# A change to a kernel

A Trainium2 kernel in raw Bass. Each change is traced through the code before it is run; then its result is given, and at the end why.

## The inputs

The reference program's inputs, by name, type and shape:

~~~text
x: float32 [12500, 128]
src: int32 [412500]
dst: int32 [412500]
edge_attr_64: float32 [412500, 64]
edge_weight: float32 [412500]
L0_gnn_W_msg_w: float32 [128, 192]
L0_gnn_W_msg_b: float32 [128]
L0_gnn_W_msg2_w: float32 [128, 128]
L0_gnn_W_msg2_b: float32 [128]
L0_gnn_W_apply_w: float32 [128, 256]
L0_gnn_W_apply_b: float32 [128]
L1_gnn_W_self: float32 [128, 128]
L1_gnn_b_self: float32 [128]
L1_gnn_W_nb: float32 [128, 128]
L1_gnn_b_nb: float32 [128]
L1_gnn_gamma: float32 [128]
L1_gnn_beta: float32 [128]
~~~

## The kernel

This version passes the check below. Parts that the changes do not touch are left out, as marked.

~~~python
import concourse.bass as bass
from concourse import mybir
from contextlib import ExitStack
F32 = mybir.dt.float32
BF16 = mybir.dt.bfloat16
I32 = mybir.dt.int32
ALU = mybir.AluOpType
ACT = mybir.ActivationFunctionType
AX = mybir.AxisListType
ds = bass.ds
P = 128
N = 12500
E = 412500
DE = 64
G = 4
T = -(-E // (P * G)) * G
EP = T * P
NG = T // G
NBODY = NG // 8
NPOOL = -(-NG // 8)
NTF, NREST = divmod(N, P)
NBATCH = -(-(N + P) // (P * G))
NT = NBATCH * G
NP = NT * P
LEN = EP // P
PARTS = 8
BIG = 3.4028234e38
LN_EPS = 1e-5
NORM_EPS = 1e-9
FILLS = -(-T // 512)
WS = ["wn", "wa1", "w2", "wa2", "wself", "wnb"]
BS = ["b_msg", "b2", "b_apply", "b_self", "b_nb", "gamma", "beta"]
def gnn(nc, x, edge_t, src_ring, dst_halo, dst_tiles, tile_base, weight_flat, mats, we, rows, out):
    p_table = nc.dram_tensor("p_table", (NP, P), F32, kind="Internal").ap()
    h_table = nc.dram_tensor("h_table", (NP, P), F32, kind="Internal").ap()
    ht_rows = nc.dram_tensor("ht_rows", (NBATCH * P, G * P), F32, kind="Internal").ap()
    self_rows = nc.dram_tensor("self_rows", (NP, P), F32, kind="Internal").ap()
    coef_flat = [nc.dram_tensor(n, (EP,), F32, kind="Internal").ap() for n in ("inv_flat", "alpha_flat")]
    with ExitStack() as ctx:
        def sb(name, shape, dt=F32):
            return ctx.enter_context(nc.sbuf_tensor(name, shape, dt))
        def sem(name):
            return ctx.enter_context(nc.semaphore(name))
        acc = sb("acc", [P, NP])
        xq = sb("xq", [P, NT, P])
# ... lines 46 to 59 left out
        onec = sb("onec", [P, 1])
        zeroc = sb("zeroc", [P, 1])
        eps = sb("eps", [P, 1])
        stat6 = sb("stat6", [P, NT, 6])
        mean = sb("mean", [P, NT])
        var = sb("var", [P, NT])
        sc_a = sb("sc_a", [P, NT])
        sc_b = sb("sc_b", [P, NT])
        keep = sb("keep", [P, 4])
# ... lines 69 to 72 left out
        def bias_rows(n):
            return bias3[:, bias_at[n]:bias_at[n] + 1, :].to_broadcast([P, G, P])
        def over4(n):
            return brow[:, BS.index(n):BS.index(n) + 1, :].to_broadcast([P, G, P])
        def four(ap):
            return ap.rearrange("p (t f) -> p t f", f=P)
        def flat(ap):
            return ap.rearrange("p t f -> p (t f)")
        def tiles(ap):
            return [ap[:, t * P:(t + 1) * P] for t in range(G)]
        def batch(c):
            return ds(c * (G * P), G * P)
        def q_rows(c):
            return xq[:, ds(c * G, G), :]
        def q_tile(c, t):
            return flat(xq[:, ds(c * G + t, 1), :])
        def u_tile(c, t):
            return acc[:, ds(c * (G * P) + t * P, P)]
        def of_tile(arr, c, t):
            return arr[:, ds(c * G + t, 1)]
        def scan_arrays(room):
            halo = room[:, 0:LEN + 2].bitcast(I32)
            eq = room[:, 3 * LEN + 2:3 * LEN + 2 + (LEN + 2) // 2].bitcast(BF16)[:, 0:LEN + 1]
            return halo, room[:, 0:LEN], room[:, LEN + 2:2 * LEN + 2], room[:, 2 * LEN + 2:3 * LEN + 2], eq
        cnt_arrays = scan_arrays(acc)
        soft_arrays = scan_arrays(flat(xq[:, :, :]))
        place = [work[:, 512 * n:512 * n + 512] for n in range(10)]
        stage = four(work[:, 10 * 512:])
        wgt = work[:, 10 * 512:10 * 512 + LEN]
        ef_ring, m1t_sb, m2_sb = work[0:DE, 0:2048], place[6:8], place[8:10]
        ring4 = [rows_ring[:, 4 * n:4 * n + 4, :] for n in range(6)]
        normed0, ht0, p_out = ring4[0:2], [flat(r) for r in ring4[2:4]], [flat(r) for r in ring4[4:6]]
        rest, split = flat(rows_ring[:, 24:28, :]), flat(rows_ring[:, 28:30, :]).bitcast(BF16)
        ht_in, sums_in, h2_out = place[4], place[2:4], place[6:10]
        h2_in, h2t, self_out = place[8:10], place[0:2], place[4:6]
        squares, self_in, fin = place[6:8] + place[2:4], place[4:6] + place[8:10], place[0:2]
        banks = [ctx.enter_context(nc.psum_tensor(f"bank{i}", [P, G * P], F32)) for i in range(8)]
        ps_z, ps_m1t, ps_m2, ps_agg = banks[0:2], banks[2:4], banks[4:6], banks[6:8]
        ps_nb = banks[2:6]
        names = """weights_loaded counts_in_loaded soft_in_loaded tile_arrays_loaded pad_zeroed constants_made
            vector_order pool_order pool_turns vector_turns
            bias_ready var0_ready root0_ready normed0_ready normed0_turned ht0_ready p_in_psum p_ready
            ends_ready ends_turned ends_read carry_ready carry_turned carry_read
            less_max_ready exp_ready scalars_ready scalars_stored
            scalars_staged scalars_turned coef_filled sums_zeroed0 dloc_ready x_reloaded
            counts_made m1t_in_psum m1t_ready m2_in_psum m2_ready onehot0_ready sums0_in_psum sums0_added
            ht_loaded pre_in_psum pre_added x1_in_psum x1_added var1_ready root1_ready scale1_ready h2_ready sums_zeroed1
            h2_turned h2t_ready self_in_psum self_ready
            onehot1_ready sums1_in_psum sums1_added
            squares_ready norms_in_psum norm_root_ready nb_sums_copied nb_in_psum u_ready
            unit_arg_ready unit_root_ready var2_ready root2_ready centred_ready scaled_ready fin_ready""".split()
        S = {n: sem(n) for n in names}
        pair_names = "ht_stored p_stored h2_loaded self_stored out_stored edges_loaded idx0_loaded idx1_loaded"
        S2 = {n: [sem(f"{n}_{h}") for h in range(2)] for n in pair_names.split()}
        S2 |= {n: [sem(f"{n}_{h}") for h in range(4)] for n in ("h2_stored", "self_loaded")}
        s_x = [sem(f"x_loaded_{n}") for n in range(4)]
        s_rows = [[sem(f"rows{layer}_gathered_{k}") for k in range(8)] for layer in range(2)]
        s_idx = [S2["idx0_loaded"], S2["idx1_loaded"]]
        block = ctx.enter_context(nc.Block())
        def later(c, lag=1):
            return not isinstance(c, int) or c >= lag
        def each(eng, count, body):
            body(0)
            with eng.Fori(1, count) as c:
                body(c)
        def rounds(eng, body, slots, lag=0):
            for c in range(slots):
                body(c, c, 0)
            with eng.Fori(1, NBATCH // slots) as i:
                for h in range(slots):
                    body(slots * i + h, h, i)
            for c in range(NBATCH // slots * slots, NBATCH + lag):
                body(c, c % slots, c // slots)
        def pairs(eng, body, lag=0):
            rounds(eng, body, 2, lag)
        def used(slots, h):
            return (NBATCH - 1 - h) // slots + 1
        def has(c, lag=0):
            return not isinstance(c, int) or 0 <= c - lag < NBATCH
        def before(c, h, i):
            return c - 1, 1 - h, (i if h else i - 1)
        def bodies(eng, body, between=(), beside=None):
            between = dict(between)
            body(0)
            at = 1
            for stop in [*sorted(between), PRE]:
                if stop > at:
                    with eng.Fori(at, stop) as i:
                        body(i)
                at = stop
                if stop in between:
                    between[stop]()
            beside = beside or body
            beside(PRE)
            with eng.Fori(PRE + 1, PRE + NBATCH - 1) as i:
                beside(i)
            beside(PRE + NBATCH - 1)
            with eng.Fori(PRE + NBATCH, NBODY) as i:
                body(i)
            for i in range(NBODY, NPOOL + 1):
                body(i)
        def live(i, k, lag):
            return not isinstance(i, int) or 0 <= 8 * i + k - lag < NG
        class Order:
            def __init__(self, eng, s):
                self.eng, self.s, self.start, self.n = eng, s, 0, 0
            def link(self, ins):
                self.n += 1
                ins.then_inc(self.s, 1)
                self.eng.wait_ge(self.s, self.start + self.n)
            def rounds(self, body, slots):
                start = self.start + self.n
                def counted(c, h, i):
                    self.start, self.n = start + c, 0
                    body(c, h, i)
                    assert self.n == 1
                rounds(self.eng, counted, slots)
                self.start, self.n = start + NBATCH, 0
        CHUNKS1 = [range(0, 6), range(6, 12), range(12, 18), range(18, 23), range(23, NBATCH)]
        def columns(arr, chunk):
            return arr[:, chunk[0] * G:(chunk[-1] + 1) * G]
        STRIDE = 4
        at_step = [1 + STRIDE * (n + 1) for n in range(11)]
        PRE = at_step[-1] + 6
        parts = [0, 24, 48, 72, NTF]
        @block.sync
        def _(sp):
            def tiled(table, t0, t1):
                return table[t0 * P:t1 * P, :].rearrange("(t p) f -> p t f", p=P)
            def table_rows(table, c):
                return table[ds(c * (G * P), G * P), :].rearrange("(t p) f -> p t f", p=P)
            sp.dma_start(cnt_arrays[0], dst_halo).then_inc(S["counts_in_loaded"], 16)
            sp.dma_start(xq[:, 0:parts[1], :], tiled(x, 0, parts[1])).then_inc(s_x[0], 16)
            sp.dma_start(brow[:, :, :].rearrange("p k f -> p (k f)"), rows.partition_broadcast(P)).then_inc(S["weights_loaded"], 16)
            for n in range(1, 4):
                sp.dma_start(xq[:, parts[n]:parts[n + 1], :], tiled(x, parts[n], parts[n + 1])).then_inc(s_x[n], 16)
            sp.wait_ge(S["pad_zeroed"], 1)
            sp.dma_start(xq[0:NREST, NTF, :], x[NTF * P:N, :]).then_inc(s_x[3], 16)
            sp.dma_start(wmat[:, :, :], mats.rearrange("k p f -> p k f")).then_inc(S["weights_loaded"], 16)
            sp.dma_start(we_sb[:, :], we).then_inc(S["weights_loaded"], 16)
# ... lines 213 to 215 left out
            def store_p(c, h, i):
                if has(c):
                    sp.wait_ge(S["ht0_ready"], c + 1)
                    sp.dma_start(ht_rows[ds(c * P, P), :], ht0[h]).then_inc(S2["ht_stored"][h], 16)
                if has(c, 1):
                    c, h, i = before(c, h, i)
# ... lines 222 to 224 left out
            def store_scalars(n):
                sp.wait_ge(S["scalars_ready"], 1 + 2 * PARTS * n)
                tot = (cnt_arrays, soft_arrays)[n][3]
                sp.dma_start(coef_flat[n].rearrange("(p l) -> p l", p=P), tot).then_inc(S["scalars_stored"], 16)
# ... lines 229 to 233 left out
            def load_idx(layer, half, h, turn=None):
                for k in range(4) if turn is not None else ():
                    sp.wait_ge(s_rows[layer][4 * h + k], 64 * turn)
                sp.dma_start(idx[:, h, :], src_ring[ds(half, 1), :, :].rearrange("a p t -> (a p) t")).then_inc(s_idx[layer][h], 16)
# ... lines 238 to 264 left out
            def load_soft():
                sp.wait_ge(S["coef_filled"], FILLS)
                sp.dma_start(soft_arrays[0], dst_halo).then_inc(S["soft_in_loaded"], 16)
                sp.dma_start(wgt, weight_flat.rearrange("(p l) -> p l", p=P)).then_inc(S["soft_in_loaded"], 16)
# ... lines 269 to 293 left out
            def store_h2(c, h, i):
                sp.wait_ge(S["h2_ready"], c + 1)
                sp.dma_start(table_rows(h_table, c), four(h2_out[h])).then_inc(S2["h2_stored"][h], 16)
            rounds(sp, store_h2, 4)
            for h in range(4):
                sp.wait_ge(S2["h2_stored"][h], 16 * used(4, h))
            def beside1(c, h, i):
                if has(c):
                    if later(c, 2):
                        sp.wait_ge(S["h2_turned"], c - 1)
                    sp.dma_start(four(h2_in[h]), table_rows(h_table, c)).then_inc(S2["h2_loaded"][h], 16)
                if has(c, 2):
                    sp.wait_ge(S["self_ready"], c - 1)
                    sp.dma_start(table_rows(self_rows, c - 2), four(self_out[h])).then_inc(S2["self_stored"][h], 16)
                if later(c):
                    for half in range(2):
                        load_idx(1, 2 * c + half, half, c)
            pairs(sp, beside1, lag=2)
            with sp.Fori(NBATCH + 2, NPOOL) as i:
                for h in range(2):
                    load_idx(1, 2 * i + h, h, i)
            for h in range(2):
                sp.wait_ge(S2["self_stored"][h], 16 * used(2, h))
            def load_self(c, h, i):
                if later(c, 4):
                    sp.wait_ge(S["u_ready"], c - 3)
                sp.dma_start(four(self_in[h]), table_rows(self_rows, c)).then_inc(S2["self_loaded"][h], 16)
            rounds(sp, load_self, 4)
            def store_out(c, h, i):
                sp.wait_ge(S["fin_ready"], c + 1)
                if isinstance(c, int) and (c + 1) * G > NTF:
                    for t in range(c * G, NTF):
                        sp.dma_start(out[t * P:(t + 1) * P, :], four(fin[h])[:, t - c * G, :]).then_inc(S2["out_stored"][h], 16)
                    sp.dma_start(out[NTF * P:N, :], four(fin[h])[0:NREST, NTF - c * G, :]).then_inc(S2["out_stored"][h], 16)
                else:
                    sp.dma_start(table_rows(out, c), four(fin[h])).then_inc(S2["out_stored"][h], 16)
            pairs(sp, store_out)
            extra = NTF - NTF // G * G
            for h in range(2):
                sp.wait_ge(S2["out_stored"][h], 16 * (used(2, h) + (extra if (NBATCH - 1) % 2 == h else 0)))
        @block.gpsimd
        def _(pool):
            pool.memset(xq[:, NTF:NT, :], 0.0).then_inc(S["pad_zeroed"], 1)
            pool.memset(ident[:, :], 0.0).then_inc(S["pool_order"], 1)
            pool.iota(iota[:, :], [[1, P]], base=0, channel_multiplier=0,
                      allow_small_or_imprecise_dtypes=True).then_inc(S["constants_made"], 1)
            pool.memset(ones_b[:, :], 1.0).then_inc(S["constants_made"], 1)
            pool.memset(onec[:, :], 1.0).then_inc(S["constants_made"], 1)
            pool.memset(eps[:, :], LN_EPS).then_inc(S["constants_made"], 1)
            pool.memset(zeroc[:, :], 0.0).then_inc(S["constants_made"], 1)
            pool.wait_ge(S["pool_order"], 1)
            pool.affine_select(out=ident[:, :], in_=ident[:, :], compare_op=ALU.not_equal, fill=1.0,
                               base=0, pattern=[[-1, P]], channel_multiplier=1).then_inc(S["constants_made"], 1)
            def gather(layer, table, i):
                used = (S["m1t_in_psum"], S["sums1_in_psum"])[layer]
                for h in range(2):
                    pool.wait_ge(s_idx[layer][h], 16 * i + 16)
                    for k in range(4):
                        if later(i):
                            pool.wait_ge(used, 8 * i + 4 * h + k - 7)
                        if k == 0 or later(i):
                            pool.sem_inc(S["pool_turns"], 1)
                        if not live(i, 4 * h + k, 0):
                            break
                        for j in range(G):
                            pool.indirect_dma_start(
                                out=rows_ring[:, 16 * h + G * k + j, :], out_offset=None, in_=table[:, :],
                                in_offset=bass.IndirectOffsetOnAxis(ap=idx[:, h, G * k + j:G * k + j + 1], axis=0),
                            ).then_inc(s_rows[layer][4 * h + k], 16)
            pool.wait_ge(S["bias_ready"], 1)
            for h in range(2):
                pool.wait_ge(S2["p_stored"][h], 16 * used(2, h))
                pool.wait_ge(S2["ht_stored"][h], 16 * used(2, h))
            each(pool, NBODY, lambda i: gather(0, p_table, i))
            gather(0, p_table, NBODY)
            with pool.Fori(0, NBATCH) as c:
                pool.wait_ge(S["x1_in_psum"], c + 1)
                pool.sem_inc(S["pool_turns"], 1)
                pool.tensor_copy(acc[:, batch(c)], zeroc[:, :].to_broadcast([P, G * P])).then_inc(S["sums_zeroed1"], 1)
            for h in range(4):
                pool.wait_ge(S2["h2_stored"][h], 16 * used(4, h))
            each(pool, NBODY, lambda i: gather(1, h_table, i))
            gather(1, h_table, NBODY)
            with pool.Fori(0, NBATCH) as c:
                pool.wait_ge(S["centred_ready"], c + 1)
                pool.sem_inc(S["pool_turns"], 1)
                u4 = four(acc[:, batch(c)])
                pool.tensor_tensor(u4, u4, over4("gamma"), ALU.mult).then_inc(S["scaled_ready"], 1)
        @block.scalar
        def _(act):
            act.wait_ge(S["constants_made"], 6)
            act.wait_ge(S["var0_ready"], 1)
            act.activation(sc_a[:, :], var[:, :], ACT.Sqrt, bias=eps[:, :]).then_inc(S["root0_ready"], 1)
            def table_p(c, h, i):
                if has(c):
                    act.wait_ge(S["normed0_turned"], c + 1)
                    if later(c, 2):
                        act.wait_ge(S["p_in_psum"], c - 1)
                        act.wait_ge(S2["ht_stored"][h], 16 * i)
                    act.activation(ht0[h], ps_z[h][:, :], ACT.Relu).then_inc(S["ht0_ready"], 1)
                if has(c, 1):
                    c, h, i = before(c, h, i)
                    act.wait_ge(S["p_in_psum"], c + 1)
                    if later(c, 2):
                        act.wait_ge(S2["p_stored"][h], 16 * i)
                    act.activation(p_out[h], ps_m1t[h][:, :], ACT.Copy).then_inc(S["p_ready"], 1)
            pairs(act, table_p, lag=1)
            def fill(n):
                for q in range(FILLS):
                    act.wait_ge(S["scalars_turned"], n * FILLS + q + 1)
                    width = min(512, T - 512 * q)
                    act.activation(coef[:, 512 * q:512 * q + width], ps_m1t[q % 2][:, 0:width], ACT.Copy).then_inc(S["coef_filled"], 1)
            act.wait_ge(S["counts_made"], 1)
            at0, at1 = 2 * LEN + 2, 3 * LEN + 2
            for a, b_ in ((0, at0), (at1, NP)):
                act.activation(acc[:, a:b_], zeroc[:, :].to_broadcast([P, b_ - a]), ACT.Copy).then_inc(S["sums_zeroed0"], 1)
            act.wait_ge(S["dloc_ready"], 1)
            act.wait_ge(S["scalars_stored"], 16)
            act.activation(acc[:, at0:at1], zeroc[:, :].to_broadcast([P, at1 - at0]), ACT.Copy).then_inc(S["sums_zeroed0"], 1)
            fill(0)
            def layer0(i):
# ... lines 415 to 425 left out
                            act.wait_ge(S["sums0_in_psum"], g - 1)
                        act.activation(m2_sb[slot], ps_m2[slot][:, :], ACT.Relu).then_inc(S["m2_ready"], 1)
            def exponentials():
                act.wait_ge(S["less_max_ready"], PARTS)
                act.activation(wgt, wgt, ACT.Exp).then_inc(S["exp_ready"], 1)
            bodies(act, layer0, {at_step[4]: exponentials})
            def copy_sums(copied, read):
                def body(c, h, i):
                    if later(c, 2):
                        act.wait_ge(read, c - 1)
                    act.activation(sums_in[h], acc[:, batch(c)], ACT.Copy).then_inc(copied, 1)
                pairs(act, body)
            fill(1)
            def scaled_rows(dst, src, c, func):
                for t in range(G):
                    at = c * G + t
                    ins = act.activation(dst(t), src(t), func, bias=mean[:, at:at + 1], scale=sc_a[:, at:at + 1])
                return ins
            for n, chunk in enumerate(CHUNKS1):
                act.wait_ge(S["var1_ready"], n + 1)
                act.activation(columns(sc_a, chunk), columns(var, chunk), ACT.Sqrt, bias=eps[:, :], scale=1.0 / P).then_inc(S["root1_ready"], 1)
                act.wait_ge(S["scale1_ready"], n + 1)
                for c in chunk:
                    h = c % 4
                    if c >= 4:
                        act.wait_ge(S2["h2_stored"][h], 16 * (c // 4))
                    scaled_rows(lambda t: four(h2_out[h])[:, t, :], lambda t: xq[:, c * G + t, :], c, ACT.Relu).then_inc(S["h2_ready"], 1)
            def self_part(c, h, i):
                act.wait_ge(S["h2_turned"], c + 1)
                if later(c, 2):
                    act.wait_ge(S["self_in_psum"], c - 1)
                act.activation(h2t[h], ps_m1t[h][:, :], ACT.Copy).then_inc(S["h2t_ready"], 1)
                act.wait_ge(S["self_in_psum"], c + 1)
                if later(c, 2):
                    act.wait_ge(S2["self_stored"][h], 16 * i)
                act.activation(self_out[h], ps_m2[h][:, :], ACT.Copy).then_inc(S["self_ready"], 1)
            pairs(act, self_part)
            act.wait_ge(S["sums1_added"], T)
            def norms(c, h, i):
                if later(c, 4):
                    act.wait_ge(S["norms_in_psum"], c - 3)
                act.activation(squares[h], acc[:, batch(c)], ACT.Square).then_inc(S["squares_ready"], 1)
            rounds(act, norms, 4)
            act.wait_ge(S["norms_in_psum"], NBATCH)
            act.activation(sc_a[:, :], ps_z[0][:, 0:NT], ACT.Sqrt).then_inc(S["norm_root_ready"], 1)
            copy_sums(S["nb_sums_copied"], S["nb_in_psum"])
            act.wait_ge(S["unit_arg_ready"], 1)
            act.activation(sc_b[:, :], sc_b[:, :], ACT.Sqrt).then_inc(S["unit_root_ready"], 1)
            act.wait_ge(S["var2_ready"], 1)
            act.activation(sc_a[:, :], sc_a[:, :], ACT.Sqrt, bias=eps[:, :]).then_inc(S["root2_ready"], 1)
        @block.vector
        def _(dve):
            order = Order(dve, S["vector_order"])
            link = order.link
            def row_stats(src, c):
                dve.sem_inc(S["vector_turns"], 1)
                for t in range(G):
                    ins = dve.bn_stats(flat(stat6[:, ds(c * G + t, 1), :]), src(c, t))
                return ins
            def mean_and_var():
                me, se, mo, so = (stat6[:, :, n] for n in (1, 2, 4, 5))
                link(dve.tensor_tensor(mean[:, :], me, mo, ALU.subtract))
                link(dve.tensor_tensor(mean[:, :], mean[:, :], mean[:, :], ALU.mult))
                link(dve.scalar_tensor_tensor(var[:, :], mean[:, :], P / 4.0, se, ALU.mult, ALU.add))
                link(dve.tensor_tensor(var[:, :], var[:, :], so, ALU.add))
                link(dve.tensor_scalar(var[:, :], var[:, :], 1.0 / P, None, ALU.mult))
                link(dve.tensor_tensor(mean[:, :], me, mo, ALU.add))
                link(dve.tensor_scalar(mean[:, :], mean[:, :], 0.5, None, ALU.mult))
            def normalise(dst, src, c, scale):
                for t in range(G):
                    ins = dve.tensor_scalar(dst(t), src(c, t), of_tile(mean, c, t), of_tile(scale, c, t), ALU.subtract, ALU.mult)
                return ins
# ... lines 498 to 500 left out
            def cuts(n):
                return [(i * LEN // n, (i + 1) * LEN // n) for i in range(n)]
# ... lines 503 to 535 left out
            def forward(arrays, mask, data, op0, op1, initial, n):
                carried_scan(arrays[2], mask, data, op0, op1, initial, False, n)
# ... lines 538 to 591 left out
            def less_max():
                for a, z in cuts(PARTS):
                    dve.tensor_tensor(wgt[:, a:z], wgt[:, a:z], tot[:, a:z], ALU.subtract).then_inc(S["less_max_ready"], 1)
            def forward_sums():
                dve.wait_ge(S["exp_ready"], 1)
                forward(soft_arrays, same_before, wgt, ALU.mult, ALU.add, 0.0, PARTS)
# ... lines 598 to 601 left out
            def clear_last_tiles():
                dve.wait_ge(S["scalars_stored"], 32)
                dve.memset(xq[:, NTF:NT, :], 0.0).then_inc(S["pad_zeroed"], 1)
# ... lines 605 to 635 left out
            def layer0(i):
                for k in range(8):
                    sums_and_onehots(i, k, 2, 0, S["sums0_in_psum"], S["sums0_added"], S["onehot0_ready"])
# ... lines 639 to 647 left out
            def raw_stats(n, chunk):
                me, se, mo, so = (stat6[:, chunk[0] * G:(chunk[-1] + 1) * G, j] for j in (1, 2, 4, 5))
                mu, v = columns(mean, chunk), columns(var, chunk)
                link(dve.tensor_tensor(mu, me, mo, ALU.subtract))
                link(dve.scalar_tensor_tensor(v, mu, P / 4.0, mu, ALU.mult, ALU.mult))
                link(dve.tensor_tensor(v, v, se, ALU.add))
                return mu, v, me, mo, so
# ... lines 655 to 664 left out
            for n, chunk in enumerate(CHUNKS1):
# ... lines 666 to 675 left out
                link(dve.tensor_tensor(mu, me, mo, ALU.add))
                dve.tensor_tensor(v, v, so, ALU.add).then_inc(S["var1_ready"], 1)
            x1_scale(n, chunk)
            def layer1(i):
                for k in range(8):
                    sums_and_onehots(i, k, 2, 0, S["sums1_in_psum"], S["sums1_added"], S["onehot1_ready"])
# ... lines 682 to 684 left out
            def beside1(i):
                layer1(i)
                dve.tensor_tensor(q_rows(i), q_rows(i), over4("beta"), ALU.add)
            each(dve, NBATCH, beside1)
            with dve.Fori(NBATCH, NBODY) as i:
                layer1(i)
            for i in range(NBODY, NPOOL + 1):
                layer1(i)
            dve.wait_ge(S["norm_root_ready"], 1)
            link(dve.tensor_scalar(sc_a[:, :], sc_a[:, :], NORM_EPS, None, ALU.add))
            link(dve.reciprocal(sc_a[:, :], sc_a[:, :]))
            def u_rows(c, h, i):
                if has(c):
                    dve.wait_ge(S["nb_in_psum"], c + 1)
                    dve.wait_ge(S2["self_loaded"][h], 16 * i + 16)
                for t in range(G) if has(c) else ():
                    ins = dve.scalar_tensor_tensor(u_tile(c, t), ps_nb[h][:, t * P:(t + 1) * P], of_tile(sc_a, c, t),
                                                   four(self_in[h])[:, t, :], ALU.mult, ALU.add)
                if has(c):
                    ins.then_inc(S["u_ready"], 1)
                if has(c, 1):
                    dve.wait_ge(S["u_ready"], c)
                    row_stats(u_tile, c - 1)
            rounds(dve, u_rows, 4, lag=1)
            link(dve.memset(keep[:, 2:3], 0.0))
            mean_and_var()
            link(dve.tensor_tensor(sc_b[:, :], mean[:, :], mean[:, :], ALU.mult))
            link(dve.tensor_tensor(sc_b[:, :], sc_b[:, :], var[:, :], ALU.add))
            dve.tensor_scalar(sc_b[:, :], sc_b[:, :], P / 4.0, None, ALU.mult).then_inc(S["unit_arg_ready"], 1)
            dve.wait_ge(S["unit_root_ready"], 1)
            link(dve.tensor_scalar(sc_b[:, :], sc_b[:, :], NORM_EPS, None, ALU.add))
            link(dve.reciprocal(sc_b[:, :], sc_b[:, :]))
            link(dve.tensor_scalar(sc_b[:, :], sc_b[:, :], 0.5, None, ALU.mult))
            link(dve.tensor_tensor(sc_a[:, :], sc_b[:, :], sc_b[:, :], ALU.mult))
            dve.tensor_tensor(sc_a[:, :], sc_a[:, :], var[:, :], ALU.mult).then_inc(S["var2_ready"], 1)
            dve.wait_ge(S["root2_ready"], 1)
            link(dve.reciprocal(sc_a[:, :], sc_a[:, :]))
            link(dve.tensor_tensor(sc_a[:, :], sc_a[:, :], sc_b[:, :], ALU.mult))
            def last(c, h, i):
                if has(c):
                    normalise(lambda t: u_tile(c, t), u_tile, c, sc_a).then_inc(S["centred_ready"], 1)
                if has(c, 2):
                    dve.wait_ge(S["scaled_ready"], c - 1)
                    if later(c, 4):
                        dve.wait_ge(S2["out_stored"][h], 16 * (i - 1))
                    dve.tensor_tensor(four(fin[h]), four(acc[:, batch(c - 2)]), q_rows(c - 2), ALU.add).then_inc(S["fin_ready"], 1)
            last(0, 0, 0)
            last(1, 1, 0)
            last(2, 0, 1)
            last(3, 1, 1)
            with dve.Fori(2, NBATCH // 2) as i:
                for h in range(2):
                    last(2 * i + h, h, i)
            for c in range(NBATCH // 2 * 2, NBATCH + 2):
                last(c, c % 2, c // 2)
        @block.tensor
        def _(pe):
            def turn(dst, src):
                for d, s in zip(tiles(dst), src):
                    ins = pe.transpose(d, s, ident[:, :])
                return ins
            def products(dst, pairs_of, bias=None):
                if bias is not None:
                    pe.matmul(four(dst), ones_b[:, :], bias_rows(bias), start=True, stop=False)
                for t in range(G):
                    for n, (left, right) in enumerate(pairs_of):
                        ins = pe.matmul(tiles(dst)[t], left[t], right[t] if isinstance(right, list) else right,
                                        start=bias is None and n == 0,
                                        stop=n == len(pairs_of) - 1 and (bias is None or t == G - 1))
                return ins
            def carry(n, back):
                pe.wait_ge(S["ends_ready"], n)
                pe.matmul(ps_z[0][0:1, 0:P], keep[:, 2:3], ident[:, :], start=True, stop=True)
                pe.matmul(ps_z[0][0:1, P:2 * P], keep[:, back:back + 1], ident[:, :], start=True, stop=True).then_inc(S["ends_turned"], 1)
                pe.wait_ge(S["carry_ready"], n)
                at = (3 if back else 2) * P
                pe.matmul(ps_z[1][:, 0:1], rowk[0:1, at:at + P], onec[0:1, 0:1], start=True, stop=True).then_inc(S["carry_turned"], 1)
                pe.wait_ge(S["ends_read"], n)
                pe.wait_ge(S["carry_read"], n)
# ... lines 764 to 781 left out
            def fill(n):
                pe.wait_ge(S["scalars_staged"], 32 * n + 32)
                for q in range(FILLS):
                    if n * FILLS + q > 1:
                        pe.wait_ge(S["coef_filled"], n * FILLS + q - 1)
                    for j in range(4 * q, min(4 * q + 4, T // P + 1)):
                        h = min(P, T - j * P)
                        ins = pe.transpose(ps_m1t[q % 2][:, (j % 4) * P:(j % 4) * P + h], stage[0:h, j, :], ident[0:h, 0:h])
                    ins.then_inc(S["scalars_turned"], 1)
# ... lines 791 to 830 left out
            for c in range(NBATCH):
                if c == 4:
                    fill(1)
                if c >= 2:
                    pe.wait_ge(S["x1_added"], c - 1)
                products(ps_z[c % 2][:, :], [(tiles(acc[:, c * G * P:(c + 1) * G * P]), w["wa2"])]).then_inc(S["x1_in_psum"], 1)
            pe.wait_ge(S["coef_filled"], 2 * FILLS)
            def layer1(i):
                for k in range(8):
                    if live(i, k, 0):
                        g, slot = 8 * i + k, k % 2
                        pe.wait_ge(s_rows[1][k], 64 * i + 64)
                        pe.wait_ge(S["onehot1_ready"], g + 1)
                        if later(g, 2):
                            pe.wait_ge(S["sums1_added"], 4 * g - 4)
                        products(ps_agg[slot][:, :], [([rows_ring[:, G * k + j, :] for j in range(G)], tiles(onehot[:, slot, :]))]).then_inc(S["sums1_in_psum"], 1)
            def beside1(c, h, i):
                pe.wait_ge(S2["h2_loaded"][h], 16 * i + 16)
                if later(c, 2):
                    pe.wait_ge(S["h2t_ready"], c - 1)
                turn(ps_m1t[h][:, :], tiles(h2_in[h])).then_inc(S["h2_turned"], 1)
                layer1(c)
                pe.wait_ge(S["h2t_ready"], c + 1)
                if later(c, 2):
                    pe.wait_ge(S["self_ready"], c - 1)
                products(ps_m2[h][:, :], [(tiles(h2t[h]), w["wself"])], "b_sn").then_inc(S["self_in_psum"], 1)
            pairs(pe, beside1)
            with pe.Fori(NBATCH, NBODY) as i:
                layer1(i)
            layer1(NBODY)
            def norms(c, h, i):
                pe.wait_ge(S["squares_ready"], c + 1)
                for t in range(G):
                    ins = pe.matmul(ps_z[0][:, ds(c * G + t, 1)], squares[h][:, t * P:(t + 1) * P], onec[:, :], start=True, stop=True)
                ins.then_inc(S["norms_in_psum"], 1)
            rounds(pe, norms, 4)
            def neighbours(c, h, i):
                pe.wait_ge(S["nb_sums_copied"], c + 1)
                if later(c, 4):
                    pe.wait_ge(S["u_ready"], c - 3)
                products(ps_nb[h][:, :], [(tiles(sums_in[h % 2]), w["wnb"])]).then_inc(S["nb_in_psum"], 1)
            rounds(pe, neighbours, 4)
_ARGS = ["x", "edge_t", "src_ring", "dst_halo", "dst_tiles", "tile_base", "weight_flat", "mats", "we", "rows"]
def kernel(x, src, dst, edge_attr_64, edge_weight, L0_gnn_W_msg_w, L0_gnn_W_msg_b, L0_gnn_W_msg2_w, L0_gnn_W_msg2_b,
           L0_gnn_W_apply_w, L0_gnn_W_apply_b, L1_gnn_W_self, L1_gnn_b_self, L1_gnn_W_nb, L1_gnn_b_nb, L1_gnn_gamma,
           L1_gnn_beta):
    import numpy as np
    import concourse.bacc as bacc
    from concourse.bass_utils import run_bass_kernel_spmd as run
    c = np.ascontiguousarray
    pad = EP - E
    dst_pad = np.pad(np.asarray(dst), (0, pad), constant_values=N)
    src_pad = np.pad(np.asarray(src), (0, pad))
    ends = np.pad(dst_pad, 1, constant_values=-1)
    edges = np.pad(np.asarray(edge_attr_64), ((0, pad), (0, 0)))
    wm, wa = np.asarray(L0_gnn_W_msg_w), np.asarray(L0_gnn_W_apply_w)
    arrays = {
        "x": c(x),
        "edge_t": c(edges.reshape(EP // 1024, 1024, DE).transpose(0, 2, 1)),
        "src_ring": c(np.pad(src_pad, (0, NPOOL * 32 * P - EP)).reshape(NPOOL * 2, 16, P).transpose(0, 2, 1)),
        "dst_halo": np.stack([ends[p * LEN:p * LEN + LEN + 2] for p in range(P)]),
        "dst_tiles": c(dst_pad.reshape(T, P).T),
        "tile_base": c(dst_pad.reshape(T, P)[:, 0]),
        "weight_flat": np.pad(np.asarray(edge_weight), (0, pad)),
        "mats": np.stack([wm[:, :P].T, wa[:, :P].T, np.asarray(L0_gnn_W_msg2_w).T, wa[:, P:].T,
                          np.asarray(L1_gnn_W_self), np.asarray(L1_gnn_W_nb)]),
        "we": c(wm[:, P:].T),
        "rows": np.concatenate([np.asarray(v) for v in (L0_gnn_W_msg_b, L0_gnn_W_msg2_b, L0_gnn_W_apply_b, L1_gnn_b_self,
                                                        L1_gnn_b_nb, L1_gnn_gamma, L1_gnn_beta)]),
    }
    nc = bacc.Bacc("TRN2", target_bir_lowering=False, num_devices=1)
    ins = [nc.dram_tensor(f"in_{n}", arrays[n].shape, mybir.dt.from_np(arrays[n].dtype), kind="ExternalInput").ap() for n in _ARGS]
    out = nc.dram_tensor("rows_out", (N, P), F32, kind="ExternalOutput").ap()
    gnn(nc, *ins, out)
    r = run(nc, [{f"in_{n}": arrays[n] for n in _ARGS}], core_ids=[0])
    return r.results[0]["rows_out"]
~~~

## The check

Each version is built for the chip and then run in the instruction-level simulator with its race detector on. The run must end, and the outputs must be finite and agree with the reference within bounds. A version can fail by a data race, a semaphore race, a deadlock, NaN or inf, wrong values, a read of memory that it has not written, or a refusal by the build. The simulator fills memory that was never written with NaN and refuses most reads of bytes that still belong to an earlier tile. The race detector takes semaphore waits and drains, with what follows from them, as order. Queue order serves between TensorE's matmuls and transposes, except in the row-tile case below; on another engine it does not order a compute instruction's write after an earlier compute instruction's read, whatever the distance. It also counts as data races, when nothing orders them, two engines on one PSUM bank and 32-partition quadrant, reads included; two matmuls from different row tiles of one tiling mode into one bank and quadrant; and two Pool instructions in which different Q7 cores both read or both write the same 16 partitions, the cores being counted from each operand's start partition. A wait on an engine's compute instruction covers its earlier compute instructions. Most reads of SBUF or PSUM bytes last written under another tensor's name are refused, padding included.

## Change 1, to the kernel above

~~~diff
--- before.py
+++ after.py
@@ -103,9 +103,10 @@
         ring4 = [rows_ring[:, 4 * n:4 * n + 4, :] for n in range(6)]
         normed0, ht0, p_out = ring4[0:2], [flat(r) for r in ring4[2:4]], [flat(r) for r in ring4[4:6]]
         rest, split = flat(rows_ring[:, 24:28, :]), flat(rows_ring[:, 28:30, :]).bitcast(BF16)
-        ht_in, sums_in, h2_out = place[4], place[2:4], place[6:10]
+        ht_in, h2_out = place[4], place[6:10]
         h2_in, h2t, self_out = place[8:10], place[0:2], place[4:6]
-        squares, self_in, fin = place[6:8] + place[2:4], place[4:6] + place[8:10], place[0:2]
+        squares, self_in = place[6:8] + place[2:4], place[4:6] + place[8:10]
+        fin = [flat(r) for r in ring4[0:4]]
         banks = [ctx.enter_context(nc.psum_tensor(f"bank{i}", [P, G * P], F32)) for i in range(8)]
         ps_z, ps_m1t, ps_m2, ps_agg = banks[0:2], banks[2:4], banks[4:6], banks[6:8]
         ps_nb = banks[2:6]
@@ -119,12 +120,12 @@
             ht_loaded pre_in_psum pre_added x1_in_psum x1_added var1_ready root1_ready scale1_ready h2_ready sums_zeroed1
             h2_turned h2t_ready self_in_psum self_ready
             onehot1_ready sums1_in_psum sums1_added
-            squares_ready norms_in_psum norm_root_ready nb_sums_copied nb_in_psum u_ready
-            unit_arg_ready unit_root_ready var2_ready root2_ready centred_ready scaled_ready fin_ready""".split()
+            squares_ready norms_in_psum norm_root_ready nb_in_psum u_ready
+            unit_arg_ready unit_root_ready var2_ready root2_ready scale2_ready centred_ready scaled_ready fin_ready""".split()
         S = {n: sem(n) for n in names}
-        pair_names = "ht_stored p_stored h2_loaded self_stored out_stored edges_loaded idx0_loaded idx1_loaded"
+        pair_names = "ht_stored p_stored h2_loaded self_stored edges_loaded idx0_loaded idx1_loaded"
         S2 = {n: [sem(f"{n}_{h}") for h in range(2)] for n in pair_names.split()}
-        S2 |= {n: [sem(f"{n}_{h}") for h in range(4)] for n in ("h2_stored", "self_loaded")}
+        S2 |= {n: [sem(f"{n}_{h}") for h in range(4)] for n in ("h2_stored", "self_loaded", "out_stored")}
         s_x = [sem(f"x_loaded_{n}") for n in range(4)]
         s_rows = [[sem(f"rows{layer}_gathered_{k}") for k in range(8)] for layer in range(2)]
         s_idx = [S2["idx0_loaded"], S2["idx1_loaded"]]
@@ -189,6 +190,7 @@
                 rounds(self.eng, counted, slots)
                 self.start, self.n = start + NBATCH, 0
         CHUNKS1 = [range(0, 6), range(6, 12), range(12, 18), range(18, 23), range(23, NBATCH)]
+        CHUNKS2 = [range(0, 5), range(5, 11), range(11, 17), range(17, 22), range(22, NBATCH)]
         def columns(arr, chunk):
             return arr[:, chunk[0] * G:(chunk[-1] + 1) * G]
         STRIDE = 4
@@ -314,23 +316,27 @@
                     load_idx(1, 2 * i + h, h, i)
             for h in range(2):
                 sp.wait_ge(S2["self_stored"][h], 16 * used(2, h))
-            def load_self(c, h, i):
-                if later(c, 4):
+            stored = [0] * 4
+            def load_self(c):
+                if c >= 4:
                     sp.wait_ge(S["u_ready"], c - 3)
-                sp.dma_start(four(self_in[h]), table_rows(self_rows, c)).then_inc(S2["self_loaded"][h], 16)
-            rounds(sp, load_self, 4)
-            def store_out(c, h, i):
+                sp.dma_start(four(self_in[c % 4]), tiled(self_rows, c * G, (c + 1) * G)).then_inc(S2["self_loaded"][c % 4], 16)
+            def store_out(c):
+                h = c % 4
                 sp.wait_ge(S["fin_ready"], c + 1)
-                if isinstance(c, int) and (c + 1) * G > NTF:
-                    for t in range(c * G, NTF):
-                        sp.dma_start(out[t * P:(t + 1) * P, :], four(fin[h])[:, t - c * G, :]).then_inc(S2["out_stored"][h], 16)
+                whole = range(c * G, min(NTF, (c + 1) * G))
+                sp.dma_start(tiled(out, whole[0], whole[-1] + 1), four(fin[h])[:, 0:len(whole), :]).then_inc(S2["out_stored"][h], 16)
+                stored[h] += 1
+                if len(whole) < G:
                     sp.dma_start(out[NTF * P:N, :], four(fin[h])[0:NREST, NTF - c * G, :]).then_inc(S2["out_stored"][h], 16)
-                else:
-                    sp.dma_start(table_rows(out, c), four(fin[h])).then_inc(S2["out_stored"][h], 16)
-            pairs(sp, store_out)
-            extra = NTF - NTF // G * G
-            for h in range(2):
-                sp.wait_ge(S2["out_stored"][h], 16 * (used(2, h) + (extra if (NBATCH - 1) % 2 == h else 0)))
+                    stored[h] += 1
+            for c in range(NBATCH + 16):
+                if c < NBATCH:
+                    load_self(c)
+                if c >= 16:
+                    store_out(c - 16)
+            for h in range(4):
+                sp.wait_ge(S2["out_stored"][h], 16 * stored[h])
         @block.gpsimd
         def _(pool):
             pool.memset(xq[:, NTF:NT, :], 0.0).then_inc(S["pad_zeroed"], 1)
@@ -374,10 +380,9 @@
                 pool.wait_ge(S2["h2_stored"][h], 16 * used(4, h))
             each(pool, NBODY, lambda i: gather(1, h_table, i))
             gather(1, h_table, NBODY)
-            with pool.Fori(0, NBATCH) as c:
+            for c in range(NBATCH):
                 pool.wait_ge(S["centred_ready"], c + 1)
-                pool.sem_inc(S["pool_turns"], 1)
-                u4 = four(acc[:, batch(c)])
+                u4 = four(acc[:, c * G * P:(c + 1) * G * P])
                 pool.tensor_tensor(u4, u4, over4("gamma"), ALU.mult).then_inc(S["scaled_ready"], 1)
         @block.scalar
         def _(act):
@@ -429,12 +434,6 @@
                 act.wait_ge(S["less_max_ready"], PARTS)
                 act.activation(wgt, wgt, ACT.Exp).then_inc(S["exp_ready"], 1)
             bodies(act, layer0, {at_step[4]: exponentials})
-            def copy_sums(copied, read):
-                def body(c, h, i):
-                    if later(c, 2):
-                        act.wait_ge(read, c - 1)
-                    act.activation(sums_in[h], acc[:, batch(c)], ACT.Copy).then_inc(copied, 1)
-                pairs(act, body)
             fill(1)
             def scaled_rows(dst, src, c, func):
                 for t in range(G):
@@ -461,18 +460,30 @@
                 act.activation(self_out[h], ps_m2[h][:, :], ACT.Copy).then_inc(S["self_ready"], 1)
             pairs(act, self_part)
             act.wait_ge(S["sums1_added"], T)
-            def norms(c, h, i):
-                if later(c, 4):
-                    act.wait_ge(S["norms_in_psum"], c - 3)
-                act.activation(squares[h], acc[:, batch(c)], ACT.Square).then_inc(S["squares_ready"], 1)
-            rounds(act, norms, 4)
-            act.wait_ge(S["norms_in_psum"], NBATCH)
-            act.activation(sc_a[:, :], ps_z[0][:, 0:NT], ACT.Sqrt).then_inc(S["norm_root_ready"], 1)
-            copy_sums(S["nb_sums_copied"], S["nb_in_psum"])
-            act.wait_ge(S["unit_arg_ready"], 1)
-            act.activation(sc_b[:, :], sc_b[:, :], ACT.Sqrt).then_inc(S["unit_root_ready"], 1)
-            act.wait_ge(S["var2_ready"], 1)
-            act.activation(sc_a[:, :], sc_a[:, :], ACT.Sqrt, bias=eps[:, :]).then_inc(S["root2_ready"], 1)
+            def squared(chunk):
+                for c in chunk:
+                    if c >= 4:
+                        act.wait_ge(S["norms_in_psum"], c - 3)
+                    act.activation(squares[c % 4], acc[:, c * G * P:(c + 1) * G * P], ACT.Square).then_inc(S["squares_ready"], 1)
+            def norm_roots(n, chunk):
+                act.wait_ge(S["norms_in_psum"], chunk[-1] + 1)
+                act.activation(columns(sc_a, chunk), columns(ps_z[0], chunk), ACT.Sqrt).then_inc(S["norm_root_ready"], 1)
+            squared(CHUNKS2[0])
+            norm_roots(0, CHUNKS2[0])
+            for n, chunk in enumerate(CHUNKS2):
+                after = CHUNKS2[n + 1] if n + 1 < len(CHUNKS2) else ()
+                if after:
+                    squared(after)
+                    norm_roots(n + 1, after)
+                act.wait_ge(S["unit_arg_ready"], n + 1)
+                act.activation(columns(sc_b, chunk), columns(sc_b, chunk), ACT.Sqrt).then_inc(S["unit_root_ready"], 1)
+                act.wait_ge(S["var2_ready"], n + 1)
+                act.activation(columns(var, chunk), columns(var, chunk), ACT.Sqrt, bias=eps[:, :]).then_inc(S["root2_ready"], 1)
+                act.wait_ge(S["scale2_ready"], n + 1)
+                for c in chunk:
+                    def rows(t):
+                        return acc[:, (c * G + t) * P:(c * G + t + 1) * P]
+                    scaled_rows(rows, rows, c, ACT.Identity).then_inc(S["centred_ready"], 1)
         @block.vector
         def _(dve):
             order = Order(dve, S["vector_order"])
@@ -690,53 +701,80 @@
                 layer1(i)
             for i in range(NBODY, NPOOL + 1):
                 layer1(i)
-            dve.wait_ge(S["norm_root_ready"], 1)
-            link(dve.tensor_scalar(sc_a[:, :], sc_a[:, :], NORM_EPS, None, ALU.add))
-            link(dve.reciprocal(sc_a[:, :], sc_a[:, :]))
-            def u_rows(c, h, i):
-                if has(c):
-                    dve.wait_ge(S["nb_in_psum"], c + 1)
-                    dve.wait_ge(S2["self_loaded"][h], 16 * i + 16)
-                for t in range(G) if has(c) else ():
-                    ins = dve.scalar_tensor_tensor(u_tile(c, t), ps_nb[h][:, t * P:(t + 1) * P], of_tile(sc_a, c, t),
+            def invert_norms(n, chunk):
+                rn = columns(sc_a, chunk)
+                dve.wait_ge(S["norm_root_ready"], n + 1)
+                link(dve.tensor_scalar(rn, rn, NORM_EPS, None, ALU.add))
+                link(dve.reciprocal(rn, rn))
+            def u_rows(c):
+                h = c % 4
+                dve.wait_ge(S["nb_in_psum"], c + 1)
+                dve.wait_ge(S2["self_loaded"][h], 16 * (c // 4) + 16)
+                for t in range(G):
+                    at = c * G + t
+                    ins = dve.scalar_tensor_tensor(acc[:, at * P:(at + 1) * P], ps_nb[h][:, t * P:(t + 1) * P], sc_a[:, at:at + 1],
                                                    four(self_in[h])[:, t, :], ALU.mult, ALU.add)
-                if has(c):
-                    ins.then_inc(S["u_ready"], 1)
-                if has(c, 1):
-                    dve.wait_ge(S["u_ready"], c)
-                    row_stats(u_tile, c - 1)
-            rounds(dve, u_rows, 4, lag=1)
-            link(dve.memset(keep[:, 2:3], 0.0))
-            mean_and_var()
-            link(dve.tensor_tensor(sc_b[:, :], mean[:, :], mean[:, :], ALU.mult))
-            link(dve.tensor_tensor(sc_b[:, :], sc_b[:, :], var[:, :], ALU.add))
-            dve.tensor_scalar(sc_b[:, :], sc_b[:, :], P / 4.0, None, ALU.mult).then_inc(S["unit_arg_ready"], 1)
-            dve.wait_ge(S["unit_root_ready"], 1)
-            link(dve.tensor_scalar(sc_b[:, :], sc_b[:, :], NORM_EPS, None, ALU.add))
-            link(dve.reciprocal(sc_b[:, :], sc_b[:, :]))
-            link(dve.tensor_scalar(sc_b[:, :], sc_b[:, :], 0.5, None, ALU.mult))
-            link(dve.tensor_tensor(sc_a[:, :], sc_b[:, :], sc_b[:, :], ALU.mult))
-            dve.tensor_tensor(sc_a[:, :], sc_a[:, :], var[:, :], ALU.mult).then_inc(S["var2_ready"], 1)
-            dve.wait_ge(S["root2_ready"], 1)
-            link(dve.reciprocal(sc_a[:, :], sc_a[:, :]))
-            link(dve.tensor_tensor(sc_a[:, :], sc_a[:, :], sc_b[:, :], ALU.mult))
-            def last(c, h, i):
-                if has(c):
-                    normalise(lambda t: u_tile(c, t), u_tile, c, sc_a).then_inc(S["centred_ready"], 1)
-                if has(c, 2):
-                    dve.wait_ge(S["scaled_ready"], c - 1)
-                    if later(c, 4):
-                        dve.wait_ge(S2["out_stored"][h], 16 * (i - 1))
-                    dve.tensor_tensor(four(fin[h]), four(acc[:, batch(c - 2)]), q_rows(c - 2), ALU.add).then_inc(S["fin_ready"], 1)
-            last(0, 0, 0)
-            last(1, 1, 0)
-            last(2, 0, 1)
-            last(3, 1, 1)
-            with dve.Fori(2, NBATCH // 2) as i:
-                for h in range(2):
-                    last(2 * i + h, h, i)
-            for c in range(NBATCH // 2 * 2, NBATCH + 2):
-                last(c, c % 2, c // 2)
+                ins.then_inc(S["u_ready"], 1)
+            def u_stats(c):
+                dve.wait_ge(S["u_ready"], c + 1)
+                for t in range(G):
+                    at = c * G + t
+                    ins = dve.bn_stats(stat6[:, at, :], acc[:, at * P:(at + 1) * P])
+                return ins
+            def unit_arg(n, chunk):
+                mu, v, me, mo, so = raw_stats(n, chunk)
+                k = columns(sc_b, chunk)
+                link(dve.tensor_tensor(mu, me, mo, ALU.add))
+                link(dve.tensor_tensor(v, v, so, ALU.add))
+                link(dve.tensor_scalar(v, v, 1.0 / P, None, ALU.mult))
+                link(dve.scalar_tensor_tensor(k, mu, 0.25, mu, ALU.mult, ALU.mult))
+                link(dve.tensor_tensor(k, k, v, ALU.add))
+                dve.tensor_scalar(k, k, P / 4.0, None, ALU.mult).then_inc(S["unit_arg_ready"], 1)
+            def unit_scale(n, chunk):
+                k, v, s = columns(sc_b, chunk), columns(var, chunk), columns(sc_a, chunk)
+                dve.wait_ge(S["unit_root_ready"], n + 1)
+                link(dve.tensor_scalar(k, k, NORM_EPS, None, ALU.add))
+                link(dve.reciprocal(k, k))
+                link(dve.tensor_scalar(k, k, 0.5, None, ALU.mult))
+                link(dve.tensor_tensor(s, k, k, ALU.mult))
+                dve.tensor_tensor(v, v, s, ALU.mult).then_inc(S["var2_ready"], 1)
+            def last_scale(n, chunk):
+                k, v, s, mu = (columns(a, chunk) for a in (sc_b, var, sc_a, mean))
+                dve.wait_ge(S["root2_ready"], n + 1)
+                link(dve.reciprocal(v, v))
+                link(dve.tensor_tensor(s, v, k, ALU.mult))
+                dve.scalar_tensor_tensor(mu, mu, -0.5, s, ALU.mult, ALU.mult).then_inc(S["scale2_ready"], 1)
+            def finish(c):
+                dve.wait_ge(S["scaled_ready"], c + 1)
+                if c >= 4:
+                    dve.wait_ge(S2["out_stored"][c % 4], 16 * (c // 4))
+                dve.tensor_tensor(four(fin[c % 4]), four(acc[:, c * G * P:(c + 1) * G * P]), xq[:, c * G:c * G + G, :], ALU.add).then_inc(S["fin_ready"], 1)
+            finished = 0
+            invert_norms(0, CHUNKS2[0])
+            u_rows(0)
+            for n, chunk in enumerate(CHUNKS2):
+                for m, c in enumerate(chunk):
+                    if c + 1 < NBATCH:
+                        if c == chunk[-1]:
+                            invert_norms(n + 1, CHUNKS2[n + 1])
+                        u_rows(c + 1)
+                    ins = u_stats(c)
+                    if n and m == 0:
+                        unit_scale(n - 1, CHUNKS2[n - 1])
+                    if n and m == 1:
+                        last_scale(n - 1, CHUNKS2[n - 1])
+                    if n > 1 and finished < CHUNKS2[n - 1][0]:
+                        finish(finished)
+                        finished += 1
+                link(ins)
+                unit_arg(n, chunk)
+            while finished < CHUNKS2[n - 1][0]:
+                finish(finished)
+                finished += 1
+            unit_scale(n, chunk)
+            last_scale(n, chunk)
+            for c in range(finished, NBATCH):
+                finish(c)
         @block.tensor
         def _(pe):
             def turn(dst, src):
@@ -858,18 +896,25 @@
             with pe.Fori(NBATCH, NBODY) as i:
                 layer1(i)
             layer1(NBODY)
-            def norms(c, h, i):
+            pe.wait_ge(S["sums1_added"], T)
+            def norms(c):
                 pe.wait_ge(S["squares_ready"], c + 1)
                 for t in range(G):
-                    ins = pe.matmul(ps_z[0][:, ds(c * G + t, 1)], squares[h][:, t * P:(t + 1) * P], onec[:, :], start=True, stop=True)
+                    at = c * G + t
+                    ins = pe.matmul(ps_z[0][:, at:at + 1], squares[c % 4][:, t * P:(t + 1) * P], onec[:, :], start=True, stop=True)
                 ins.then_inc(S["norms_in_psum"], 1)
-            rounds(pe, norms, 4)
-            def neighbours(c, h, i):
-                pe.wait_ge(S["nb_sums_copied"], c + 1)
-                if later(c, 4):
+            def neighbours(c):
+                if c >= 4:
                     pe.wait_ge(S["u_ready"], c - 3)
-                products(ps_nb[h][:, :], [(tiles(sums_in[h % 2]), w["wnb"])]).then_inc(S["nb_in_psum"], 1)
-            rounds(pe, neighbours, 4)
+                products(ps_nb[c % 4][:, :], [(tiles(acc[:, c * G * P:(c + 1) * G * P]), w["wnb"])]).then_inc(S["nb_in_psum"], 1)
+            for c in CHUNKS2[0]:
+                norms(c)
+            for n, chunk in enumerate(CHUNKS2):
+                after = CHUNKS2[n + 1] if n + 1 < len(CHUNKS2) else ()
+                for m, c in enumerate(chunk):
+                    neighbours(c)
+                    for later_c in () if m < 2 else after[2 * (m - 2):2 * (m - 1)] if m + 1 < len(chunk) else after[2 * (m - 2):]:
+                        norms(later_c)
 _ARGS = ["x", "edge_t", "src_ring", "dst_halo", "dst_tiles", "tile_base", "weight_flat", "mats", "we", "rows"]
 def kernel(x, src, dst, edge_attr_64, edge_weight, L0_gnn_W_msg_w, L0_gnn_W_msg_b, L0_gnn_W_msg2_w, L0_gnn_W_msg2_b,
            L0_gnn_W_apply_w, L0_gnn_W_apply_b, L1_gnn_W_self, L1_gnn_b_self, L1_gnn_W_nb, L1_gnn_b_nb, L1_gnn_gamma,
~~~

### Trace

1. Hunks in order.
- Buffers: `sums_in` goes; `fin` moves from `place[0:2]` to `ring4[0:4]` (four slots in `rows_ring`).
- Semaphores: `nb_sums_copied` goes, `scale2_ready` comes, `out_stored` has four members.
- `CHUNKS2`: 0-4, 5-10, 11-16, 17-21, 22-24.
- Sync: loads of `self_rows` and stores of `out` merge into one loop with a distance of 16.
- Pool: the gamma loop is unrolled, without `pool_turns`.
- Scalar: `copy_sums` goes; squares, norm roots, later roots and centring (`Identity`, in place on `acc`) run by chunk.
- Vector: `invert_norms`, `u_rows`, `u_stats`, `unit_arg`, `unit_scale`, `last_scale`, `finish` interleave.
- Tensor: waits on `sums1_added`; `neighbours` reads `acc` directly; `norms` runs ahead by a chunk.

2. Constants. T = 3224, NBATCH = 25, NT = 100, NG = 806, NTF = 97, NREST = 84. 806 groups of 4 tiles give `sums1_added` = 3224 = T, so the new Tensor wait is met. Semaphores grow by two, from about 114 to 116, below the 256 on the core, of which some are reserved.

3. Does `neighbours` read settled sums, and is `acc` kept until then? Tensor waits `sums1_added` >= T, and `norms(0)` waits `squares_ready` 1, which carries Scalar's earlier work. `u_rows(c)` overwrites batch c only after `nb_in_psum` >= c+1. Scalar's square of batch c also reads it. `norms(c)` precedes `neighbours(c)` on Tensor (norms 0-4 first; 5,6 / 7,8 / 9,10 after neighbours 2, 3, 4) and waits `squares_ready` c+1. Both readers are finished when Vector writes.

4. Bank `ps_z[0]`: can Scalar's root read meet a norms matmul? `norm_roots(0)` waits `norms_in_psum` >= 5. The next write, `norms(5)`, waits `squares_ready` >= 6, incremented by a square issued after `norm_roots(0)`; the wait covers earlier Scalar instructions. The same holds at 11, 17 and 22, since `squared(after)` always follows the previous root. The last root waits 25, after which nothing writes. No overlap.

5. Banks 2-5: `neighbours(c)` for c >= 4 waits `u_ready` >= c-3, so `u_rows(c-4)` has read its bank. For c = 0..3 the former readers were Scalar's `self_part` copies, covered by `squares_ready`. The removed `nb_sums_copied` wait is thereby replaced.

6. Squares ring: slot c%4 is rewritten after `norms_in_psum` >= c-3, so norms(c-4) has read it. Its places 6, 7, 2, 3 are disjoint from `self_in` in 4, 5, 8, 9.

7. Can Scalar, Vector and Tensor block each other? First chunk: norms 0-4 and root 0 complete; Vector does u 0 to 4, then at c = 4 `invert_norms(1)` wants root 2. Scalar wants norms 11, which Tensor reaches after `neighbours(4)` (needs `u_ready` 1). Met. Then u(5), `unit_arg(0)`; Scalar has passed `norm_roots(1)` and takes the root; `unit_scale(0)` at c = 5, `last_scale(0)` at c = 6. Scalar centres chunk 0 and squares 11-16. Norms 11-16 follow neighbours 7, 8, 9, of which 9 needs `u_ready` 6: done. `invert_norms(2)` at c = 10 is met. At c = 16 and c = 21, roots 4 and 5 need Scalar past `scale2_ready` 2 and 3, given at c = 12 and c = 18. In chunk 3 the slices give 22,23 then 24; in the last chunk `after` is empty. All 25 norms are issued.

8. Merged Sync loop: load 17 sits behind `store_out(0)`. `store_out(0)` wants `fin_ready` 1; `finish(0)` is issued at Vector c = 11, after u(12) and before u(13). Load 16 wants `u_ready` 13, which u(12) gives. Then `finish(4)` at c = 15 wants `out_stored[0]` 16, from `store_out(0)`, met. u(17) at c = 16 needs load 17: met. At c = 17, u(18) needs load 18, behind `store_out(1)`; `fin_ready` 2 came at c = 12. `finish(8)` at c = 20 wants `out_stored[0]` 32, from `store_out(4)` at Sync trip 20, after load 20 (`u_ready` 17): met. u(24) at c = 23 needs load 24, behind `store_out(7)`; finish(7) ran at c = 19. `finish(12)` at c = 24 wants 48, from `store_out(8)` in Sync trip 24. Then 13-16 and 17-24 drain. No cycle.

9. Final stores: c = 24 has `whole` = range(96, 97): one tile, then 84 rows from column tile 1. `stored[0]` = 7+1 = 8, final wait 128. Before that each slot has one store at a time, so `16 * (c // 4)` is exact; `finish(24)` waits 96 before either final store is issued.

10. `fin` in `rows_ring` slots 0-15: is a gather or a Tensor read still open? Every live gather (last group 805) is awaited by Tensor through `s_rows[1][k]`, and the layer 1 products precede `neighbours`. Vector waits `nb_in_psum` long before `finish(0)`. The shape after `flat` is [P, 512], the same as `p_out`. Closed.

11. Vector's own hazards. `u_stats(c)` waits `u_ready` c+1. `link(ins)` increments on the chunk's last bn_stats and waits, with no other link in between, since each last trip has m >= 2; `unit_arg` then reads finished `stat6`. The increment is attached after `finish` was emitted, but to an earlier instruction in the same queue, and the count stays in order. `sc_a`: the write in `unit_scale` follows `unit_root_ready`, itself after `unit_arg_ready`, so the scalar reads of `u_rows` are covered. `s` in `last_scale` is rewritten after `root2_ready`, which follows `var2_ready`. `mu` is rewritten after links. The removed memset of `keep` served as the link that `link(ins)` now gives.

12. Values. `raw_stats` gives (me-mo)²·P/4 + se, then + so and /P: the old variance. `k` = 0.25·mu² + v = mean² + var, times P/4: the old argument. `sc_a` = k/sqrt(k²·var+eps). Bias = -0.5·mu·s = -mean·s, and ACTIVATE computes func(scale·in + bias), as the Trainium skill's page "ScalarE: Activation LUTs" states; identity gives (u-mean)·s. Equal to the old `normalise`.

13. Order on `acc` afterwards. Scalar writes batch c in place after `scale2_ready`, which covers the bn_stats reads. Pool waits `centred_ready` c+1, Vector `scaled_ready` c+1. Pool touches only SBUF, on disjoint batches. `xq` with beta was written by Vector before its last sums, covered through `sums1_added` and `nb_in_psum`. Closed.

14. `mean`, `var` and `sc_b` chunks are disjoint columns, and the older Scalar reads of them are covered by `squares_ready` through Tensor. Left-out lines (`sums_and_onehots`, `x1_scale` and others) are not guessed at; none of the removed names appears in the other printed lines.

15. Weighing. No fault was found. The riskiest new access is the chunked read of `ps_z[0]` by Scalar between Tensor's norms, closed by `pe.wait_ge(S["squares_ready"], c + 1)`. The second is the store-load interleave, closed by the order that step 8 traced: `store_out(0)` right behind load 16, `finish(0)` ahead of `u_rows(17)`, and the later loads and stores likewise. The forecast is a pass.

Verdict before the run: it passes the check (chance of passing: 87 in 100).

### Result

The version passed the check. It also gave the right result on a Trainium2 chip.

## Why change 1 passed

A near version deadlocked:

~~~text
DeadlockException: Deadlock detected!
simulate(): machine quiescent with 67 timeline(s) still parked — deadlock:
  core 0 I-1649: parked on SemWait { wait: SyncWait { sync_type: semaphore, id: 169, ant_name: Some("centred_ready"), wait_mode: sem_ge_imm, wait_value: Some(12), wait_reg: None }, receive_overhead_ns: 35 }
  core 0 I-16773: parked on SemWait { wait: SyncWait { sync_type: semaphore, id: 194, ant_name: Some("out_stored_0"), wait_mode: sem_ge_imm, wait_value: Some(16), wait_reg: None }, receive_overhead_ns: 7 }
[cut]
~~~

From that version to this one:

~~~diff
--- before.py
+++ after.py
@@ -317,20 +317,23 @@
             for h in range(2):
                 sp.wait_ge(S2["self_stored"][h], 16 * used(2, h))
-            def load_self(c, h, i):
-                if later(c, 4):
+            stored = [0] * 4
+            def load_self(c):
+                if c >= 4:
                     sp.wait_ge(S["u_ready"], c - 3)
-                sp.dma_start(four(self_in[h]), table_rows(self_rows, c)).then_inc(S2["self_loaded"][h], 16)
-            rounds(sp, load_self, 4)
-            stored = [0] * 4
-            for c in range(NBATCH):
+                sp.dma_start(four(self_in[c % 4]), tiled(self_rows, c * G, (c + 1) * G)).then_inc(S2["self_loaded"][c % 4], 16)
+            def store_out(c):
                 h = c % 4
                 sp.wait_ge(S["fin_ready"], c + 1)
                 whole = range(c * G, min(NTF, (c + 1) * G))
-                sp.dma_start(out[whole[0] * P:(whole[-1] + 1) * P, :].rearrange("(t p) f -> p t f", p=P),
-                             four(fin[h])[:, 0:len(whole), :]).then_inc(S2["out_stored"][h], 16)
+                sp.dma_start(tiled(out, whole[0], whole[-1] + 1), four(fin[h])[:, 0:len(whole), :]).then_inc(S2["out_stored"][h], 16)
                 stored[h] += 1
                 if len(whole) < G:
                     sp.dma_start(out[NTF * P:N, :], four(fin[h])[0:NREST, NTF - c * G, :]).then_inc(S2["out_stored"][h], 16)
                     stored[h] += 1
+            for c in range(NBATCH + 16):
+                if c < NBATCH:
+                    load_self(c)
+                if c >= 16:
+                    store_out(c - 16)
             for h in range(4):
                 sp.wait_ge(S2["out_stored"][h], 16 * stored[h])
~~~

The easiest place to break is the single Sync queue that now both loads `self_rows` and stores `out`. `load_self(c)` waits `u_ready` c-3. `finish(c)` waits `out_stored[c % 4]` at `16 * (c // 4)` once c >= 4.

Vector issues `finish(0)` at c = 11 and `finish(4)` at c = 15, after `u_rows(16)` has brought `u_ready` to 17.

In the near version every load stood before every store. Load 20 passes at 17, but load 21 needs 18, and that comes from `u_rows(17)`, behind `finish(4)`. `finish(4)` needs `out_stored_0` at 16, from a store behind load 21. The message shows that wait: `out_stored_0`, value 16, which is likely Vector's. Pool's `centred_ready` 12 fits as a consequence, since only batches 0 to 10 were centred.

`for c in range(NBATCH + 16):` with `if c >= 16:` puts `store_out(0)` right after load 16, which needs `u_ready` of only 13. `finish(0)` also precedes `u_rows(17)`, the first user of load 17. The rule comes from the code: a queue passes its waits in order, so a blocked load holds every later store. The near version on a chip: not run. In the older kernel `last` began after all of `u_rows`, so loads before stores were harmless.

The trace in hindsight. The forecast was right. Step 8 decided it: it ran the Sync order against `finish(0)`, `finish(4)`, `finish(8)` and `finish(12)`, and its trip numbers recount correctly. One step is false. Step 2 says "from about 114 to 116"; the printed lists give 116 before and 118 after, still below the 256 on the core, of which some are reserved. Step 15 ranked the interleave second, behind the `ps_z[0]` read, though the near version fell at the interleave. The pass settles step 14's left-out lines for the simulator, and the right result was also obtained on the chip.

To carry over. When loads and stores of two ring buffers share one issuing queue and the consumer starts finishing before it has used all loads, trace which load wait stands in front of the first store that the consumer needs, and which store stands in front of each load.
